# Re-plan of PSUM bank use and the step schedule for the pair-sum stage, with both batches' output accumulators kept in one bank

A Trainium2 kernel in raw Bass, reviewed for correctness before it was run.

## The reference

~~~python
import numpy as np
import jax
import jax.numpy as jnp
def _softmax(x, axis=-1):
    return jax.nn.softmax(x, axis=axis)
def _gelu(x):
    return jax.nn.gelu(x, approximate=True)
def _silu(x):
    return jax.nn.silu(x)
def _sigmoid(x):
    return jax.nn.sigmoid(x)
def _layernorm(x, axis=-1, eps=1e-05):
    m = jnp.mean(x, axis=axis, keepdims=True)
    v = jnp.var(x, axis=axis, keepdims=True)
    return (x - m) / jnp.sqrt(v + eps)
def _scatter_add(tgt, idx, src, axis=0):
    return tgt.at[idx].add(src)
def _segment_sum(src, seg, n):
    return jax.ops.segment_sum(src, seg, n)
kernel_name = 'mk_rec_standalone_d1_rec_r8_6adf0b'
def setup_inputs(seed: int=0):
    np.random.seed(seed)
    _w = jnp.asarray
    def _rec_inputs():
        import jax
        import jax.numpy as jnp
        _rk = jax.random.key(seed)
        r_x = -0.000611745 + 1.00059 * jax.random.normal(jax.random.fold_in(_rk, 1), (512, 39, 64), jnp.float32)
        return r_x
    r_x = _rec_inputs()
    def _L0_rec_setup():
        import jax, jax.numpy as jnp
        import numpy as np
        B, M, D = (1024, 39, 64)
        H1, H2 = (128, 128)
        def _cin_forward(x, Ws):
            x0 = x
            h = x
            outs = []
            for W in Ws:
                h = jnp.einsum('bid,bjd,ijh->bhd', x0, h, W)
                outs.append(h)
            out = jnp.concatenate(outs, axis=1)
            return out.sum(axis=-1)
        key = jax.random.key(seed)
        kx, k0, k1 = jax.random.split(key, 3)
        x = jax.random.normal(kx, (B, M, D), dtype=jnp.float32)
        W0 = jax.random.uniform(k0, (M, M, H1), minval=-0.05, maxval=0.05, dtype=jnp.float32)
        W1 = jax.random.uniform(k1, (M, H1, H2), minval=-0.05, maxval=0.05, dtype=jnp.float32)
        return {'x': x, 'W0': W0, 'W1': W1}
    _L0_rec_all = _L0_rec_setup()
    _L0_rec_in = {k: v for k, v in _L0_rec_all.items() if k in ('W0', 'W1')}
    del _L0_rec_all
    return {'r_x': r_x, 'L0_rec_W0': _L0_rec_in['W0'], 'L0_rec_W1': _L0_rec_in['W1']}
def reference(r_x, L0_rec_W0, L0_rec_W1):
    import jax
    import jax.numpy as jnp
    def _L0_rec_ref(x, W0, W1):
        import jax, jax.numpy as jnp
        import numpy as np
        B, M, D = (1024, 39, 64)
        H1, H2 = (128, 128)
        def _cin_forward(x, Ws):
            x0 = x
            h = x
            outs = []
            for W in Ws:
                h = jnp.einsum('bid,bjd,ijh->bhd', x0, h, W)
                outs.append(h)
            out = jnp.concatenate(outs, axis=1)
            return out.sum(axis=-1)
        return _cin_forward(x, (W0, W1))
    y = _L0_rec_ref(r_x, L0_rec_W0, L0_rec_W1)
    return y
_drawn_inputs = setup_inputs
def setup_inputs(seed=0):
    import zlib
    import numpy as np
    out = dict(_drawn_inputs(seed))
    spreads = {}
    factors = {}
    for name, (base, spread) in spreads.items():
        noise = np.random.default_rng([zlib.crc32(name.encode()), seed]).standard_normal(out[name].shape)
        drawn = base * np.exp(spread * noise) if base else spread * noise
        out[name] = jnp.asarray(drawn.astype(out[name].dtype))
    for name, factor in factors.items():
        out[name] = (out[name] * factor).astype(out[name].dtype)
    return out
~~~

## The kernel before

This version passed the check below.

~~~python
from contextlib import ExitStack
import concourse.bass as bass
from concourse import mybir
F32 = mybir.dt.float32
ALU = mybir.AluOpType
ONE = 20
PLACES = 40
H0 = list(range(20))
H1 = list(range(21, 40))
N0 = list(range(8))
P0 = list(range(8, 20))
P1 = list(range(21, 32))
N1 = list(range(32, 40))
ROWS = 32
ROW0 = (8, 0)
LIST = 230
SLOTS = 115
EXTRAS = 10
OWN = SLOTS - EXTRAS
X_MAIN = 9
X_N1 = 58
X_N0 = 68
X_WORDS = 78
X_PLACES = list(range(11, 20)) + list(range(40)) + list(range(21, 30)) + N1 + [32, 33] + N0 + [0, 1]
COPIES = 20
FOREIGN = list(range(EXTRAS, EXTRAS + 20))
def lists():
    first = [(i, (i - 9 + k) % 20) for i in range(20) for k in range(10)] + [(10 + i, i) for i in range(10)]
    second = [(21 + i, 21 + (i + k) % 19) for i in range(19) for k in range(10)]
    copies = [(20 + i, ONE) for i in range(COPIES)]
    near = [[[(n + i, n + (i + k) % 8) for i in range(8)] + [(n + i, n + i + 4) for i in range(k, k + 2)]
             for k in (0, 2)] for n in (0, 32)]
    first = near[1][0] + first + near[1][1]
    second = copies[:EXTRAS] + near[0][0] + near[0][1] + second + copies[EXTRAS:]
    assert len(first) == len(second) == LIST
    return first, second
def slot_pairs():
    first, second = lists()
    last = LIST - EXTRAS
    return [first[:SLOTS], second[:SLOTS], first[last:] + first[SLOTS:last], second[last:] + second[SLOTS:last]]
def v_tables():
    names = [("A0", l) for l in H0] + [("AN", l) for l in H0]
    names += [("B0", l) for l in H1] + [("BN", l) for l in H1] + [("BX", l) for l in N0]
    return {name: i for i, name in enumerate(names)}
def terms(which, pair):
    table = v_tables()
    a, b = pair
    both = [(a, b)] if a == b else [(a, b), (b, a)]
    if which and a in N0:
        return [(table["BX", l], m) for l, m in both]
    kept = P1 if which else P0
    return [(table["AB"[which] + ("0" if m in kept else "N"), l], m) for l, m in both]
V_ROWS = len(v_tables())
def piece(quarter, row, rows, slot, slots, row_step=1, slot_step=1):
    return quarter, range(row, row + rows * row_step, row_step), range(slot, slot + slots * slot_step, slot_step)
ONES = [[piece(0, ONE - 8, 1, EXTRAS, 105), piece(1, 0, 20, 1, 1)], [piece(2, ONE - 8, 1, EXTRAS, 105), piece(1, 0, 20, 2, 1)],
        [piece(3, ONE, 1, EXTRAS, 105), piece(1, 0, 20, 3, 1)], [piece(1, ONE, 1, FOREIGN[-1] + 1, 85), piece(1, 0, 20, 4, 2)],
        [piece(1, 0, 20, 6, 4)], [piece(3, 0, 20, 0, 5)], [piece(3, 0, 20, 5, 5)]]
NEAR = [[piece(0, 24, 8, 0, 8), piece(0, 25, 4, 8, 1, 2), piece(0, 24, 4, 9, 1, 2),
         piece(2, 24, 8, 0, 2, 1, 4), piece(2, 24, 8, 1, 2, 1, 4), piece(2, 25, 4, 2, 2, 2, 4), piece(2, 25, 4, 8, 1, 2),
         piece(2, 24, 4, 3, 2, 2, 4), piece(2, 24, 4, 9, 1, 2)]]
def height(pieces):
    return sum(len(rows) * len(slots) for _, rows, slots in pieces)
def near_rows(pair_of):
    seen, chunks = set(), []
    for pieces in NEAR:
        rows = []
        for quarter, some_rows, slots in pieces:
            for row in some_rows:
                for slot in slots:
                    a, b = pair_of[quarter][slot]
                    c = row + ROW0[quarter % 2]
                    product = tuple(sorted((a, b, c)))
                    rows.append(None if product in seen else product)
                    seen.add(product)
        chunks.append(rows)
    return chunks
IN_BANK = 4
TURNS = -(-OWN // IN_BANK) + 1
NEAR_TURN = 19
NEAR_STRIPS = [(0, strip, strip) for strip in range(4)]
def first_slot(k):
    return EXTRAS + IN_BANK * (k - (k > NEAR_TURN))
def own_slots(k):
    return [] if k == NEAR_TURN else range(first_slot(k), min(first_slot(k) + IN_BANK, SLOTS))
def mixed_order(pair_of):
    waiting = [[] for _ in range(4)]
    for quarter, steps in enumerate(waiting):
        for k in range(TURNS):
            if k == NEAR_TURN:
                for i, (chunk, _, strip) in enumerate(NEAR_STRIPS):
                    if strip == quarter:
                        steps += [[k, V_ROWS + len(N1) * i + n, chunk, N1[n], 1] for n in range(len(N1))]
                continue
            of = [terms(quarter % 2, pair_of[quarter][j]) for j in own_slots(k)]
            first = len(steps)
            for t in range(2):
                for place, some in enumerate(of):
                    if t >= len(some):
                        continue
                    row, m = some[t]
                    last = steps[-1] if len(steps) > first else None
                    if last and last[1] == row and last[2] + last[4] == place and last[3] + last[4] == m:
                        last[4] += 1
                    else:
                        steps.append([k, row, place, m, 1])
    free, now, order = [0] * 4, 0, []
    while any(waiting):
        behind = min(steps[0][0] for steps in waiting if steps)
        quarter = min((q for q in range(4) if waiting[q] and waiting[q][0][0] <= behind + 1),
                      key=lambda q: (max(free[q], now), -sum(step[4] for step in waiting[q])))
        k, row, place, m, count = waiting[quarter].pop(0)
        order.append((k, quarter, row, place, m, count))
        now = max(free[quarter], now)
        free[quarter] = now + count
    return order
def cin_kernel(nc: bass.Bass, x: bass.AP, u_list: bass.AP, w1: bass.AP, v_first: bass.AP, v_second: bass.AP,
               w0_ones: bass.AP, v_near: bass.AP, out: bass.AP):
    P, ALL_PAIRS, _ = x.shape
    HID = w1.shape[0]
    HALF = P // 2
    PAIRS = 32
    UNIT = 8
    GROUP = 4
    B = 2 * PAIRS
    BATCHES = ALL_PAIRS // PAIRS
    BATCH_UNITS = PAIRS // UNIT
    UNITS = ALL_PAIRS // UNIT
    GROUPS = ALL_PAIRS // GROUP
    BATCH_GROUPS = PAIRS // GROUP
    BANK = 512
    PROD_RING = 4
    X_RING = 6
    PROD = UNIT * 2 * LIST
    XU = UNIT * X_WORDS
    WORDS = 53120
    DIRECT = HID // 8
    PIECES = 8
    PIECE = HID // PIECES
    W1_LOADS = [(0, 1), (1, 2), (2, 4), (4, 8)]
    assert IN_BANK == BANK // HID
    NEAR_WORDS = len(NEAR_STRIPS) * len(N1) * ROWS
    CHUNKS = len(ONES) + len(NEAR)
    ITEMS = SLOTS - EXTRAS + CHUNKS
    ctx = ExitStack()
    with ctx:
        def sem(name):
            return ctx.enter_context(nc.semaphore(name))
        arena = ctx.enter_context(nc.sbuf_tensor("arena", [P, WORDS], F32))
        psum = ctx.enter_context(nc.psum_tensor("psum", [P, 8 * BANK], F32))
        used = [0]
        def take(words):
            at = used[0]
            used[0] += words
            assert used[0] <= WORDS
            return at
        def view(start, *dims, rows=(0, P)):
            return bass.AP(arena, rows[0] * WORDS + start, [[WORDS, rows[1] - rows[0]]] + [[s, n] for s, n in dims])
        def bank_view(start, *dims, rows=(0, P)):
            return bass.AP(psum, rows[0] * 8 * BANK + start,
                           [[8 * BANK, rows[1] - rows[0]]] + [[s, n] for s, n in dims])
        c0 = take(OWN * HID)
        s0 = [take(SLOTS * B) for _ in range(2)]
        take(EXTRAS * B)
        prod0 = take(PROD_RING * PROD)
        x0 = take(X_RING * XU)
        w0_ones0 = take(len(ONES) * HID)
        c_near0 = take(len(NEAR) * HID)
        mask0 = take(1)
        apart0 = take(2 * CHUNKS * B)
        stage0 = take(2 * HID)
        out_sb0 = take(2 * HID)
        v0 = apart0
        v_near0 = v0 + V_ROWS * ROWS
        assert v_near0 + NEAR_WORDS <= WORDS
        v_second0 = s0[0]
        w0_ones_second0 = v_second0 + V_ROWS * ROWS
        v_near_second0 = w0_ones_second0 + len(ONES) * HID
        assert v_near_second0 + NEAR_WORDS <= s0[1]
        w1_0 = s0[1] + EXTRAS * B
        u0 = w1_0 + PLACES * HID
        u_raw0 = u0 + 4 * OWN
        zeros0 = prod0
        assert u_raw0 + 8 * OWN <= prod0
        u_loaded = [sem(f"u_loaded{i}") for i in range(2)]
        zeros_ready = sem("zeros_ready")
        u_ready = sem("u_ready")
        w1_loaded = [sem(f"w1_loaded{i}") for i in range(len(W1_LOADS))]
        v_loaded = sem("v_loaded")
        v_ready = sem("v_ready")
        out1_loaded = sem("out1_loaded")
        out1_ready = sem("out1_ready")
        mask_cleared = sem("mask_cleared")
        mask_ready = sem("mask_ready")
        direct_filled = sem("direct_filled")
        direct_copied = sem("direct_copied")
        direct_moved = sem("direct_moved")
        near_loaded = sem("near_loaded")
        near_ready = sem("near_ready")
        mixed_filled = sem("mixed_filled")
        c_added = sem("c_added")
        x_loaded = [sem(f"x_loaded{i}") for i in range(X_RING)]
        prod_ready = sem("prod_ready")
        filled = sem("filled")
        emptied = sem("emptied")
        last_emptied = sem("last_emptied")
        apart_moved = [sem(f"apart_moved{i}") for i in range(2)]
        near_moved = [sem(f"near_moved{i}") for i in range(2)]
        batch_done = sem("batch_done")
        staged = sem("staged")
        out_ready = sem("out_ready")
        out_stored = sem("out_stored")
        PAIR_OF = slot_pairs()
        def mixed_bank(k):
            return k if k < 8 else k % 4
        COUPLES = [4, 6, 0]
        def couple(g):
            return g % 2 if g < BATCH_GROUPS else (g - BATCH_GROUPS) % 3
        def last_user(g):
            earlier = [e for e in range(g) if couple(e) == couple(g)]
            return earlier[-1] if earlier else None
        SUMS_BEHIND = {9: 0, 14: 1, 18: 2, 23: 3}
        PRODUCTS_BEHIND = {8: 2, 13: 3, 18: 4, 23: 5}
        BY_DVE = [1, 4, 6, 9, 12]
        def direct_by_dve(groups):
            return sum(i < groups for i in BY_DVE)
        def direct_by_act(groups):
            return groups - direct_by_dve(groups)
        def direct_part(i, odd, q):
            return (view(c0 + 8 * i + odd, (HID, OWN), (4, 2), (2, 2), rows=(HALF * q, HALF * q + HALF)),
                    bank_view(i % 4 * 2 * BANK + 2 * OWN * q, (2, OWN), (BANK, 2), (1, 2),
                              rows=(HALF * odd, HALF * odd + HALF)))
        LAST_BY_DVE = [GROUPS - 5, GROUPS - 3, GROUPS - 1]
        def sums_part(g, odd, q):
            n, in_batch = divmod(g, BATCH_GROUPS)
            return (view(s0[n % 2] + EXTRAS * q * B + 8 * in_batch + 4 * odd, (B, SLOTS), (2, 2), (1, 2),
                         rows=(HALF * q, HALF * q + HALF)),
                    bank_view(COUPLES[couple(g)] * BANK + 2 * SLOTS * q, (2, SLOTS), (BANK, 2), (1, 2),
                              rows=(HALF * odd, HALF * odd + HALF)))
        def wait_emptied(engine, groups):
            by_dve = sum(g < groups for g in LAST_BY_DVE)
            engine.wait_ge(emptied, groups - by_dve)
            if by_dve:
                engine.wait_ge(last_emptied, by_dve)
        def move_apart(engine, n, chunks, part=0, parts=1):
            i = 0
            moved_of = near_moved if chunks.start == len(ONES) else apart_moved
            for chunk, pieces in enumerate(ONES + NEAR):
                at = 0
                for quarter, rows, slots in pieces:
                    slot = slots.start + (SLOTS if quarter >= 2 and slots.start < EXTRAS else 0)
                    moved = len(rows) * len(slots)
                    if chunk in chunks:
                        if i % parts == part:
                            source = bass.AP(arena, (ROWS * quarter + rows.start) * WORDS + s0[n % 2] + slot * B,
                                             [[rows.step * WORDS, len(rows)], [slots.step * B, len(slots)], [1, B]])
                            engine.dma_start(view(apart0 + (CHUNKS * (n % 2) + chunk) * B, (1, B), rows=(at, at + moved)),
                                             source).then_inc(moved_of[n % 2], 16)
                        i += 1
                    at += moved
        block = ctx.enter_context(nc.Block())
        @block.sync
        def _(sp):
            def load_x(u):
                sp.dma_start(view(x0 + u % X_RING * XU, (X_WORDS, UNIT), (1, X_WORDS)),
                             x[:, u * UNIT:(u + 1) * UNIT, :]).then_inc(x_loaded[u % X_RING], 16)
            def load_w1(i):
                words = PLACES * PIECE
                p0, p1 = W1_LOADS[i]
                sp.dma_start(view(w1_0 + p0 * words, (words, p1 - p0), (1, words)), w1[:, p0:p1, :])\
                    .then_inc(w1_loaded[i], 16)
            load_w1(0)
            for which in range(2):
                sp.dma_start(view(u_raw0 + 4 * which * OWN, (1, 4 * OWN)), u_list[which]).then_inc(u_loaded[which], 16)
            sp.wait_ge(u_loaded[1], 16)
            for i in range(1, len(W1_LOADS)):
                load_w1(i)
            sp.wait_ge(w1_loaded[1], 16)
            sp.dma_start(view(v0, (1, V_ROWS * ROWS)), v_first).then_inc(v_loaded, 16)
            sp.dma_start(view(v_second0, (1, V_ROWS * ROWS)), v_second).then_inc(v_loaded, 16)
            sp.wait_ge(w1_loaded[-1], 16)
            for u in range(BATCH_UNITS):
                load_x(u)
            sp.dma_start(view(w0_ones0, (1, len(ONES) * HID)), w0_ones[0]).then_inc(out1_loaded, 16)
            sp.dma_start(view(w0_ones_second0, (1, len(ONES) * HID)), w0_ones[1]).then_inc(out1_loaded, 16)
            for half, at in enumerate((v_near0, v_near_second0)):
                sp.dma_start(view(at, (1, NEAR_WORDS)), v_near[half]).then_inc(near_loaded, 16)
            for u in range(BATCH_UNITS, X_RING):
                load_x(u)
            def gather(n):
                wait_emptied(sp, BATCH_GROUPS * (n + 1))
                if n == 0:
                    sp.wait_ge(c_added, TURNS)
                if n >= 2:
                    sp.wait_ge(batch_done, n - 1)
                move_apart(sp, n, range(len(ONES)), 0, 2 if n == BATCHES - 1 else 1)
            def store(n):
                sp.wait_ge(out_ready, n + 1)
                sp.dma_start(out[n * B:(n + 1) * B, :], view(out_sb0, (1, 2 * HID), rows=(0, HALF)))\
                    .then_inc(out_stored, 16)
            for u in range(UNITS):
                if u + X_RING < UNITS:
                    sp.wait_ge(filled, 2 * (u + 1))
                    load_x(u + X_RING)
                n, turn = divmod(u, BATCH_UNITS)
                if turn == BATCH_UNITS - 1:
                    gather(n)
                if turn == 2 and n >= 2:
                    store(n - 2)
            for n in range(BATCHES - 2, BATCHES):
                store(n)
            sp.wait_ge(out_stored, 16 * BATCHES)
        @block.vector
        def _(dve):
            add = nc.vector.tensor_tensor
            mult = nc.vector.tensor_tensor
            nc.vector.memset(view(zeros0, (1, LIST)), 0.0).then_inc(zeros_ready, 1)
            for which in range(2):
                raw, words = u_raw0 + 4 * which * OWN, 2 * OWN
                dve.wait_ge(u_loaded[which], 16)
                add(view(u0 + which * words, (1, words)), view(raw, (1, words)), view(raw + words, (1, words)), ALU.add)\
                    .then_inc(u_ready, 1)
            def products(u):
                x, to = x0 + u % X_RING * XU, prod0 + u % PROD_RING * PROD
                dve.wait_ge(x_loaded[u % X_RING], 16 * (u // X_RING + 1))
                if u >= PROD_RING:
                    dve.wait_ge(filled, 2 * (u - PROD_RING + 1))
                T, TO = (X_WORDS, UNIT), (2 * LIST, UNIT)
                second = to + LIST
                main, half = x + X_MAIN, x + X_MAIN + 21
                ends = LIST - EXTRAS
                nc.vector.tensor_copy(view(second, TO, (ends, 2), (1, EXTRAS)),
                                      view(main + 20, T, (EXTRAS, 2), (1, EXTRAS)))
                for at, near, ends in ((to, x + X_N1, ends), (second + EXTRAS, x + X_N0, EXTRAS)):
                    mult(view(at, TO, (ends, 2), (1, 8)), view(near, T, (0, 2), (1, 8)), view(near, T, (2, 2), (1, 8)),
                         ALU.mult)
                    mult(view(at + 8, TO, (ends, 2), (1, 2)), view(near, T, (2, 2), (1, 2)),
                         view(near + 4, T, (2, 2), (1, 2)), ALU.mult)
                mult(view(to + EXTRAS, TO, (10, 20), (1, 10)), view(main, T, (1, 20), (0, 10)),
                     view(x, T, (1, 20), (1, 10)), ALU.mult)
                mult(view(to + EXTRAS + 200, TO, (1, 10)), view(main + 10, T, (1, 10)), view(main, T, (1, 10)), ALU.mult)
                mult(view(second + FOREIGN[-1] + 1, TO, (10, 19), (1, 10)), view(half, T, (1, 19), (0, 10)),
                     view(half, T, (1, 19), (1, 10)), ALU.mult).then_inc(prod_ready, 1)
            def take_out(n):
                dve.wait_ge(staged, n + 1)
                if n >= 1:
                    dve.wait_ge(out_stored, 16 * n)
                add(view(out_sb0, (1, 2 * HID), rows=(0, HALF)),
                    bank_view((2 + n % 2) * BANK, (1, 2 * HID), rows=(0, HALF)),
                    view(stage0, (1, 2 * HID), rows=(0, HALF)), ALU.add).then_inc(out_ready, 1)
            for i in BY_DVE:
                dve.wait_ge(direct_filled, i + 1)
                for odd in range(2):
                    for q in range(2):
                        to, source = direct_part(i, odd, q)
                        done = nc.vector.tensor_copy(to, source)
                done.then_inc(direct_moved, 1)
                if i == 9:
                    dve.wait_ge(v_loaded, 32)
                    v = view(v0, (1, V_ROWS * ROWS))
                    add(v, v, view(v_second0, (1, V_ROWS * ROWS)), ALU.add).then_inc(v_ready, 1)
            products(0)
            products(1)
            dve.wait_ge(direct_copied, direct_by_act(DIRECT))
            dve.wait_ge(direct_moved, direct_by_dve(DIRECT))
            dve.wait_ge(mask_ready, 1)
            for k in range(TURNS):
                dve.wait_ge(mixed_filled, k + 1)
                bank = mixed_bank(k) * BANK
                if k == NEAR_TURN:
                    for chunk, part, strip in NEAR_STRIPS:
                        done = nc.vector.tensor_copy(
                            view(c_near0 + chunk * HID, (1, HID), rows=(ROWS * part, ROWS * part + ROWS)),
                            bank_view(bank + chunk * HID, (1, HID), rows=(ROWS * strip, ROWS * strip + ROWS)))
                else:
                    words = len(own_slots(k)) * HID
                    c, mixed_terms = view(c0 + (first_slot(k) - EXTRAS) * HID, (1, words)), bank_view(bank, (1, words))
                    if first_slot(k) < FOREIGN[-1]:
                        done = nc.vector.scalar_tensor_tensor(c, c, view(mask0, (1, 1)), mixed_terms, ALU.mult, ALU.add)
                    else:
                        done = add(c, c, mixed_terms, ALU.add)
                done.then_inc(c_added, 1)
                if k == 7:
                    dve.wait_ge(out1_loaded, 32)
                    w = view(w0_ones0, (1, len(ONES) * HID))
                    add(w, w, view(w0_ones_second0, (1, len(ONES) * HID)), ALU.add).then_inc(out1_ready, 1)
                    dve.wait_ge(near_loaded, 32)
                    v = view(v_near0, (1, NEAR_WORDS))
                    add(v, v, view(v_near_second0, (1, NEAR_WORDS)), ALU.add).then_inc(near_ready, 1)
                if k in PRODUCTS_BEHIND:
                    products(PRODUCTS_BEHIND[k])
            for u in range(max(PRODUCTS_BEHIND.values()) + 1, UNITS):
                n, turn = divmod(u, BATCH_UNITS)
                if turn == 1 and n >= 3:
                    take_out(n - 3)
                products(u)
            for g in LAST_BY_DVE:
                dve.wait_ge(filled, g + 1)
                for odd in range(2):
                    for q in range(2):
                        to, source = sums_part(g, odd, q)
                        done = nc.vector.tensor_copy(to, source)
                done.then_inc(last_emptied, 1)
                if g == LAST_BY_DVE[0]:
                    take_out(BATCHES - 3)
            for n in range(BATCHES - 2, BATCHES):
                take_out(n)
        @block.gpsimd
        def _(pool):
            for value, rows in ((1.0, (0, ROWS)), (0.0, (ROWS, HALF)), (1.0, (HALF, P))):
                done = nc.gpsimd.memset(view(mask0, (1, 1), rows=rows), value)
            done.then_inc(mask_cleared, 1)
            pool.wait_ge(mask_cleared, 1)
            nc.gpsimd.memset(view(mask0, (1, 1), rows=(ROWS, ROWS + len(N0))), 1.0).then_inc(mask_ready, 1)
            for n in range(BATCHES):
                wait_emptied(pool, BATCH_GROUPS * (n + 1))
                if n == 0:
                    pool.wait_ge(c_added, TURNS)
                if n >= 2:
                    pool.wait_ge(batch_done, n - 1)
                move_apart(pool, n, range(len(ONES), CHUNKS))
        @block.scalar
        def _(act):
            for i in range(DIRECT):
                if i in BY_DVE:
                    continue
                act.wait_ge(direct_filled, i + 1)
                for odd in range(2):
                    for q in range(2):
                        to, source = direct_part(i, odd, q)
                        done = nc.scalar.copy(to, source)
                done.then_inc(direct_copied, 1)
            def stage(n):
                act.wait_ge(batch_done, n + 1)
                if n >= 1:
                    act.wait_ge(out_ready, n)
                nc.scalar.copy(view(stage0, (1, 2 * HID), rows=(0, HALF)),
                               bank_view((2 + n % 2) * BANK, (1, 2 * HID), rows=(HALF, P))).then_inc(staged, 1)
            act.wait_ge(v_ready, 1)
            act.wait_ge(out1_ready, 1)
            act.wait_ge(near_ready, 1)
            for g in range(GROUPS):
                n, in_batch = divmod(g, BATCH_GROUPS)
                if in_batch == 0 and n >= 2:
                    stage(n - 2)
                if g in LAST_BY_DVE:
                    continue
                act.wait_ge(filled, g + 1)
                for odd in range(2):
                    for q in range(2):
                        to, source = sums_part(g, odd, q)
                        done = nc.scalar.copy(to, source)
                done.then_inc(emptied, 1)
            wait_emptied(act, GROUPS)
            act.wait_ge(batch_done, BATCHES - 2)
            move_apart(act, BATCHES - 1, range(len(ONES)), 1, 2)
            for n in range(BATCHES - 2, BATCHES):
                stage(n)
        @block.tensor
        def _(pe):
            pe.wait_ge(zeros_ready, 1)
            for i in range(4):
                for c in range(4):
                    nc.tensor.matmul(bank_view(7 * BANK, (1, LIST), rows=(ROWS * c, ROWS * c + ROWS)),
                                     view(zeros0, (1, ROWS)), view(zeros0, (1, LIST)), start=True, stop=True)
            for i in range(DIRECT):
                if i >= 4:
                    pe.wait_ge(direct_copied, direct_by_act(i - 3))
                    if direct_by_dve(i - 3):
                        pe.wait_ge(direct_moved, direct_by_dve(i - 3))
                for k in range(8 * i, 8 * i + 8):
                    piece, at = divmod(k, PIECE)
                    for load, (p0, _) in enumerate(W1_LOADS):
                        if at == 0 and piece == p0:
                            pe.wait_ge(w1_loaded[load], 16)
                    two, odd = divmod(k % 8, 2)
                    for which in range(2):
                        c = 2 * odd + which
                        if k == 0:
                            pe.wait_ge(u_ready, which + 1)
                        done = nc.tensor.matmul(
                            bank_view((i % 4 * 2 + two // 2) * BANK + two % 2, (2, 2 * OWN),
                                      rows=(ROWS * c, ROWS * c + ROWS)),
                            view(w1_0 + piece * PLACES * PIECE + ROW0[which] * PIECE + at, (PIECE, ROWS)),
                            view(u0 + which * 2 * OWN, (1, 2 * OWN)), start=True, stop=True)
                done.then_inc(direct_filled, 1)
            def mixed_bank_free(k):
                if k < 8:
                    pe.wait_ge(direct_copied, direct_by_act(DIRECT - 4 + k // 2 + 1))
                    pe.wait_ge(direct_moved, direct_by_dve(DIRECT - 4 + k // 2 + 1))
                else:
                    pe.wait_ge(c_added, k - 8 + 1 if k < 12 else k - 4 + 1)
            def sums(g):
                u, turn = divmod(g, 2)
                before = last_user(g)
                if before is not None:
                    wait_emptied(pe, before + 1)
                else:
                    pe.wait_ge(c_added, COUPLES[couple(g)] + 2 if g < BATCH_GROUPS else TURNS)
                if turn == 0:
                    pe.wait_ge(prod_ready, u + 1)
                for m in range(2):
                    for odd in range(2):
                        pair = GROUP * turn + 2 * odd + m
                        for r in range(2):
                            rows = (HALF * r, HALF * r + HALF)
                            for which in range(2):
                                c = 2 * odd + which
                                done = nc.tensor.matmul(
                                    bank_view((COUPLES[couple(g)] + r) * BANK + m, (2, LIST),
                                              rows=(ROWS * c, ROWS * c + ROWS)),
                                    view(x0 + u % X_RING * XU + pair * X_WORDS + X_MAIN + ROW0[which], (1, ROWS), rows=rows),
                                    view(prod0 + u % PROD_RING * PROD + pair * 2 * LIST + which * LIST, (1, LIST), rows=rows),
                                    start=True, stop=True)
                done.then_inc(filled, 1)
            def weigh(item):
                n, i = divmod(item, ITEMS)
                at = (2 + n % 2) * BANK
                if i == 0:
                    wait_emptied(pe, BATCH_GROUPS * (n + 1))
                    if n == 0:
                        pe.wait_ge(c_added, TURNS)
                    if n >= 2:
                        pe.wait_ge(out_ready, n - 1)
                if i < SLOTS - EXTRAS:
                    j, side = EXTRAS + i, item % 2
                    nc.tensor.matmul(bank_view(at + HID, (1, HID), rows=(HALF * side, HALF * side + HALF)),
                                     view(s0[n % 2] + j * B, (1, B)), view(c0 + (j - EXTRAS) * HID, (1, HID)),
                                     start=i < 2, stop=True, skip_group_check=True)
                    return
                if i == SLOTS - EXTRAS:
                    if n == 0:
                        pe.wait_ge(out1_ready, 1)
                    pe.wait_ge(apart_moved[n % 2], 16 * sum(len(pieces) for pieces in ONES) * (n // 2 + 1))
                    pe.wait_ge(near_moved[n % 2], 16 * sum(len(pieces) for pieces in NEAR) * (n // 2 + 1))
                chunk = i - (SLOTS - EXTRAS)
                side, rows = item % 2, (0, height((ONES + NEAR)[chunk]))
                near = chunk >= len(ONES)
                w = c_near0 + (chunk - len(ONES)) * HID if near else w0_ones0 + chunk * HID
                done = nc.tensor.matmul(
                    bank_view(at + HID if near else at, (1, HID), rows=(HALF * side, HALF * side + HALF)),
                    view(apart0 + (CHUNKS * (n % 2) + chunk) * B, (1, B), rows=rows), view(w, (1, HID), rows=rows),
                    start=False, stop=True, skip_group_check=True)
                if i == ITEMS - 1:
                    done.then_inc(batch_done, 1)
            pe.wait_ge(v_ready, 1)
            order = mixed_order(PAIR_OF)
            last_step = {step[0]: i for i, step in enumerate(order)}
            banks_begun, quarters_begun = set(), set()
            for i, (k, c, row, place, m, count) in enumerate(order):
                if k not in banks_begun:
                    mixed_bank_free(k)
                    if k == NEAR_TURN:
                        pe.wait_ge(near_ready, 1)
                    banks_begun.add(k)
                done = nc.tensor.matmul(
                    bank_view(mixed_bank(k) * BANK + place * HID, (1, count * HID), rows=(ROWS * c, ROWS * c + ROWS)),
                    view(v0 + row * ROWS, (1, ROWS)),
                    view(w1_0 + m * PIECE, (PIECE, count), (PLACES * PIECE, PIECES), (1, PIECE)),
                    start=(k, c) not in quarters_begun, stop=True, skip_group_check=True)
                quarters_begun.add((k, c))
                if i == last_step[k]:
                    done.then_inc(mixed_filled, 1)
                    if k in SUMS_BEHIND:
                        sums(2 * SUMS_BEHIND[k])
                        sums(2 * SUMS_BEHIND[k] + 1)
            LEAD = {15: 10, 18: 10, 21: 6}
            weighed = 0
            for g in range(BATCH_GROUPS, GROUPS):
                sums(g)
                behind = g - BATCH_GROUPS + 1
                if behind % len(COUPLES) == 0:
                    until = ITEMS * behind // BATCH_GROUPS + LEAD.get(behind % (3 * BATCH_GROUPS), 0)
                    if behind % BATCH_GROUPS:
                        until -= until % 2
                    for item in range(weighed, until):
                        weigh(item)
                    weighed = until
            for item in range(weighed, ITEMS * BATCHES):
                weigh(item)
def kernel(r_x, L0_rec_W0, L0_rec_W1):
    import numpy as _np
    import concourse.bacc as _bacc
    from concourse import mybir as _mybir
    from concourse.bass_utils import run_bass_kernel_spmd as _run
    x, w0, w1 = (_np.asarray(a) for a in (r_x, L0_rec_W0, L0_rec_W1))
    batch, fields, dim = x.shape
    hid = w0.shape[2]
    f32 = _np.float32
    def field(place):
        return place if place < ONE else place - 1
    by_row = x.reshape(batch // 4, 2, 2, fields, dim).transpose(1, 4, 0, 2, 3).reshape(2 * dim, batch // 2, fields)
    places = _np.ones((2 * dim, batch // 2, PLACES), f32)
    for p in H0 + H1:
        places[:, :, p] = by_row[:, :, field(p)]
    w1_places = _np.zeros((hid, PLACES, w1.shape[2]), f32)
    for p in H0 + H1:
        w1_places[:, p] = w1[field(p)]
    pairs = slot_pairs()
    u_list = _np.zeros((2, hid, 2, 2 * OWN), f32)
    for quarter in range(4):
        for j, (a, b) in enumerate(pairs[quarter][EXTRAS:]):
            u_list[quarter % 2, :, 0, quarter // 2 * OWN + j] = w0[field(a), field(b)]
            if a != b:
                u_list[quarter % 2, :, 1, quarter // 2 * OWN + j] = w0[field(b), field(a)]
    w0_ones = _np.zeros((2, 128, len(ONES), hid), f32)
    for i, pieces in enumerate(ONES):
        at = 0
        for quarter, rows, slots in pieces:
            for r in rows:
                for slot in slots:
                    a, b = pairs[quarter][slot]
                    b = r + ROW0[quarter % 2] if b == ONE else b
                    w0_ones[0, at, i] = w0[field(a), field(b)]
                    if a != b:
                        w0_ones[1, at, i] = w0[field(b), field(a)]
                    at += 1
    v = _np.zeros((2, hid, V_ROWS, ROWS), f32)
    for (name, l), row in v_tables().items():
        which = "AB".index(name[0])
        own, far, near, kept = (H1, H0, N0, P1) if which else (H0, H1, N1, P0)
        for r in range(ROWS):
            c = r + ROW0[which]
            if c == ONE:
                continue
            if name[1] == "X":
                full, single = c in near and (c - l) % 2 == 1, False
            elif c in far:
                full, single = True, False
            else:
                full = name[1] == "N" and c in kept and (l not in kept or c > l)
                single = name[1] == "N" and c == l
            if full or single:
                v[0, :, row, r] = w0[field(l), field(c)]
            if full:
                v[1, :, row, r] = w0[field(c), field(l)]
    near = near_rows(pairs)
    v_near = _np.zeros((2, hid, len(NEAR_STRIPS), len(N1), ROWS), f32)
    for i, (chunk, part, _) in enumerate(NEAR_STRIPS):
        for r, product in enumerate(near[chunk][ROWS * part:ROWS * part + ROWS]):
            for m in set(product or ()):
                a, b = (product[t] for t in range(3) if t != product.index(m))
                v_near[0, :, i, m - N1[0], r] = w0[field(a), field(b)]
                if a != b:
                    v_near[1, :, i, m - N1[0], r] = w0[field(b), field(a)]
    w1_pieces = w1_places.reshape(hid, PLACES, 8, -1).transpose(0, 2, 1, 3)
    laid_out = (("x", places[:, :, X_PLACES]), ("u_list", u_list.reshape(2, hid, -1)), ("w1", w1_pieces.reshape(hid, 8, -1)),
                ("v_first", v[0].reshape(hid, -1)), ("v_second", v[1].reshape(hid, -1)),
                ("w0_ones", w0_ones.reshape(2, 128, -1)), ("v_near", v_near.reshape(2, hid, -1)))
    nc = _bacc.Bacc("TRN2", target_bir_lowering=False, num_devices=1)
    arrays, args = {}, []
    for name, a in laid_out:
        a = _np.ascontiguousarray(a)
        arrays[f"in_{name}"] = a
        args.append(nc.dram_tensor(f"in_{name}", a.shape, _mybir.dt.from_np(a.dtype), kind="ExternalInput").ap())
    out_shape = (batch, w0.shape[2] + w1.shape[2])
    args.append(nc.dram_tensor("out", out_shape, _mybir.dt.float32, kind="ExternalOutput").ap())
    cin_kernel(nc, *args)
    r = _run(nc, [arrays], core_ids=[0])
    return r.results[0]["out"]
~~~

## The change

The change frees a PSUM bank by keeping the output accumulators of two successive batches in the two halves of bank 2. The freed bank 3 serves as a seventh bank for the pair sums: every seventh group is computed in two halves there, between whole groups that keep rotating over the three bank couples. A `STEPS` table replaces the group number as the unit that `filled`, `emptied` and `last_emptied` count. The spread of `weigh` items over the sums is redone in turns of four steps, so that PE waits less for evacuation.

~~~diff
--- before.py
+++ after.py
@@ -213,12 +213,21 @@
         PAIR_OF = slot_pairs()
         def mixed_bank(k):
             return k if k < 8 else k % 4
         COUPLES = [4, 6, 0]
-        def couple(g):
-            return g % 2 if g < BATCH_GROUPS else (g - BATCH_GROUPS) % 3
-        def last_user(g):
-            earlier = [e for e in range(g) if couple(e) == couple(g)]
+        OUT_BANK, HALF_BANK = 2, 3
+        TURN = 4
+        SECOND_HALF_AT = [2, 2, 2, 2, 0, 1, 1, 2]
+        STEPS = [(g, None, g % 2) for g in range(BATCH_GROUPS)]
+        for i, at in enumerate(SECOND_HALF_AT):
+            g = BATCH_GROUPS + 7 * i
+            STEPS += [(g + c, None, c) for c in range(3)] + [(g + 3, 0, None)]
+            whole = [(g + 4 + c, None, c) for c in range(3)]
+            STEPS += whole[:at] + [(g + 3, 1, None)] + whole[at:]
+        def steps_of(groups):
+            return 1 + max(i for i, step in enumerate(STEPS) if step[0] < groups)
+        def last_user(i):
+            earlier = [e for e in range(i) if STEPS[e][2] == STEPS[i][2]]
             return earlier[-1] if earlier else None
         SUMS_BEHIND = {9: 0, 14: 1, 18: 2, 23: 3}
         PRODUCTS_BEHIND = {8: 2, 13: 3, 18: 4, 23: 5}
         BY_DVE = [1, 4, 6, 9, 12]
@@ -230,17 +239,21 @@
             return (view(c0 + 8 * i + odd, (HID, OWN), (4, 2), (2, 2), rows=(HALF * q, HALF * q + HALF)),
                     bank_view(i % 4 * 2 * BANK + 2 * OWN * q, (2, OWN), (BANK, 2), (1, 2),
                               rows=(HALF * odd, HALF * odd + HALF)))
         LAST_BY_DVE = [GROUPS - 5, GROUPS - 3, GROUPS - 1]
-        def sums_part(g, odd, q):
+        def sums_part(step, odd, q):
+            g, half, some_couple = step
             n, in_batch = divmod(g, BATCH_GROUPS)
-            return (view(s0[n % 2] + EXTRAS * q * B + 8 * in_batch + 4 * odd, (B, SLOTS), (2, 2), (1, 2),
-                         rows=(HALF * q, HALF * q + HALF)),
-                    bank_view(COUPLES[couple(g)] * BANK + 2 * SLOTS * q, (2, SLOTS), (BANK, 2), (1, 2),
-                              rows=(HALF * odd, HALF * odd + HALF)))
-        def wait_emptied(engine, groups):
-            by_dve = sum(g < groups for g in LAST_BY_DVE)
-            engine.wait_ge(emptied, groups - by_dve)
+            at = s0[n % 2] + EXTRAS * q * B + 8 * in_batch + 4 * odd
+            to_rows, rows = (HALF * q, HALF * q + HALF), (HALF * odd, HALF * odd + HALF)
+            if half is None:
+                return (view(at, (B, SLOTS), (2, 2), (1, 2), rows=to_rows),
+                        bank_view(COUPLES[some_couple] * BANK + 2 * SLOTS * q, (2, SLOTS), (BANK, 2), (1, 2), rows=rows))
+            return (view(at + half, (B, SLOTS), (2, 2), rows=to_rows),
+                    bank_view(HALF_BANK * BANK + 2 * SLOTS * q, (2, SLOTS), (1, 2), rows=rows))
+        def wait_emptied(engine, steps):
+            by_dve = sum(step[0] in LAST_BY_DVE for step in STEPS[:steps])
+            engine.wait_ge(emptied, steps - by_dve)
             if by_dve:
                 engine.wait_ge(last_emptied, by_dve)
         def move_apart(engine, n, chunks, part=0, parts=1):
             i = 0
@@ -287,9 +300,9 @@
                 sp.dma_start(view(at, (1, NEAR_WORDS)), v_near[half]).then_inc(near_loaded, 16)
             for u in range(BATCH_UNITS, X_RING):
                 load_x(u)
             def gather(n):
-                wait_emptied(sp, BATCH_GROUPS * (n + 1))
+                wait_emptied(sp, steps_of(BATCH_GROUPS * (n + 1)))
                 if n == 0:
                     sp.wait_ge(c_added, TURNS)
                 if n >= 2:
                     sp.wait_ge(batch_done, n - 1)
@@ -299,9 +312,9 @@
                 sp.dma_start(out[n * B:(n + 1) * B, :], view(out_sb0, (1, 2 * HID), rows=(0, HALF)))\
                     .then_inc(out_stored, 16)
             for u in range(UNITS):
                 if u + X_RING < UNITS:
-                    sp.wait_ge(filled, 2 * (u + 1))
+                    sp.wait_ge(filled, steps_of(2 * (u + 1)))
                     load_x(u + X_RING)
                 n, turn = divmod(u, BATCH_UNITS)
                 if turn == BATCH_UNITS - 1:
                     gather(n)
@@ -323,9 +336,9 @@
             def products(u):
                 x, to = x0 + u % X_RING * XU, prod0 + u % PROD_RING * PROD
                 dve.wait_ge(x_loaded[u % X_RING], 16 * (u // X_RING + 1))
                 if u >= PROD_RING:
-                    dve.wait_ge(filled, 2 * (u - PROD_RING + 1))
+                    dve.wait_ge(filled, steps_of(2 * (u - PROD_RING + 1)))
                 T, TO = (X_WORDS, UNIT), (2 * LIST, UNIT)
                 second = to + LIST
                 main, half = x + X_MAIN, x + X_MAIN + 21
                 ends = LIST - EXTRAS
@@ -345,9 +358,9 @@
                 dve.wait_ge(staged, n + 1)
                 if n >= 1:
                     dve.wait_ge(out_stored, 16 * n)
                 add(view(out_sb0, (1, 2 * HID), rows=(0, HALF)),
-                    bank_view((2 + n % 2) * BANK, (1, 2 * HID), rows=(0, HALF)),
+                    bank_view(OUT_BANK * BANK + n % 2 * 2 * HID, (1, 2 * HID), rows=(0, HALF)),
                     view(stage0, (1, 2 * HID), rows=(0, HALF)), ALU.add).then_inc(out_ready, 1)
             for i in BY_DVE:
                 dve.wait_ge(direct_filled, i + 1)
                 for odd in range(2):
@@ -393,16 +406,18 @@
                 n, turn = divmod(u, BATCH_UNITS)
                 if turn == 1 and n >= 3:
                     take_out(n - 3)
                 products(u)
-            for g in LAST_BY_DVE:
-                dve.wait_ge(filled, g + 1)
+            for i, step in enumerate(STEPS):
+                if step[0] not in LAST_BY_DVE:
+                    continue
+                dve.wait_ge(filled, i + 1)
                 for odd in range(2):
                     for q in range(2):
-                        to, source = sums_part(g, odd, q)
+                        to, source = sums_part(step, odd, q)
                         done = nc.vector.tensor_copy(to, source)
                 done.then_inc(last_emptied, 1)
-                if g == LAST_BY_DVE[0]:
+                if step[0] == LAST_BY_DVE[0]:
                     take_out(BATCHES - 3)
             for n in range(BATCHES - 2, BATCHES):
                 take_out(n)
         @block.gpsimd
@@ -412,9 +427,9 @@
             done.then_inc(mask_cleared, 1)
             pool.wait_ge(mask_cleared, 1)
             nc.gpsimd.memset(view(mask0, (1, 1), rows=(ROWS, ROWS + len(N0))), 1.0).then_inc(mask_ready, 1)
             for n in range(BATCHES):
-                wait_emptied(pool, BATCH_GROUPS * (n + 1))
+                wait_emptied(pool, steps_of(BATCH_GROUPS * (n + 1)))
                 if n == 0:
                     pool.wait_ge(c_added, TURNS)
                 if n >= 2:
                     pool.wait_ge(batch_done, n - 1)
@@ -434,25 +449,28 @@
                 act.wait_ge(batch_done, n + 1)
                 if n >= 1:
                     act.wait_ge(out_ready, n)
                 nc.scalar.copy(view(stage0, (1, 2 * HID), rows=(0, HALF)),
-                               bank_view((2 + n % 2) * BANK, (1, 2 * HID), rows=(HALF, P))).then_inc(staged, 1)
+                               bank_view(OUT_BANK * BANK + n % 2 * 2 * HID, (1, 2 * HID), rows=(HALF, P))).then_inc(staged, 1)
             act.wait_ge(v_ready, 1)
             act.wait_ge(out1_ready, 1)
             act.wait_ge(near_ready, 1)
-            for g in range(GROUPS):
-                n, in_batch = divmod(g, BATCH_GROUPS)
-                if in_batch == 0 and n >= 2:
-                    stage(n - 2)
-                if g in LAST_BY_DVE:
+            batches_begun = 0
+            for i, step in enumerate(STEPS):
+                n = step[0] // BATCH_GROUPS
+                if n == batches_begun:
+                    batches_begun += 1
+                    if n >= 2:
+                        stage(n - 2)
+                if step[0] in LAST_BY_DVE:
                     continue
-                act.wait_ge(filled, g + 1)
+                act.wait_ge(filled, i + 1)
                 for odd in range(2):
                     for q in range(2):
-                        to, source = sums_part(g, odd, q)
+                        to, source = sums_part(step, odd, q)
                         done = nc.scalar.copy(to, source)
                 done.then_inc(emptied, 1)
-            wait_emptied(act, GROUPS)
+            wait_emptied(act, len(STEPS))
             act.wait_ge(batch_done, BATCHES - 2)
             move_apart(act, BATCHES - 1, range(len(ONES)), 1, 2)
             for n in range(BATCHES - 2, BATCHES):
                 stage(n)
@@ -489,36 +507,37 @@
                     pe.wait_ge(direct_copied, direct_by_act(DIRECT - 4 + k // 2 + 1))
                     pe.wait_ge(direct_moved, direct_by_dve(DIRECT - 4 + k // 2 + 1))
                 else:
                     pe.wait_ge(c_added, k - 8 + 1 if k < 12 else k - 4 + 1)
-            def sums(g):
+            def sums(i):
+                g, half, some_couple = STEPS[i]
                 u, turn = divmod(g, 2)
-                before = last_user(g)
+                before = last_user(i)
                 if before is not None:
                     wait_emptied(pe, before + 1)
                 else:
-                    pe.wait_ge(c_added, COUPLES[couple(g)] + 2 if g < BATCH_GROUPS else TURNS)
-                if turn == 0:
+                    pe.wait_ge(c_added, COUPLES[some_couple] + 2 if g < BATCH_GROUPS else TURNS)
+                if turn == 0 and not half:
                     pe.wait_ge(prod_ready, u + 1)
-                for m in range(2):
+                for m in range(2) if half is None else [half]:
                     for odd in range(2):
                         pair = GROUP * turn + 2 * odd + m
                         for r in range(2):
                             rows = (HALF * r, HALF * r + HALF)
+                            at = HALF_BANK * BANK + r if half is not None else (COUPLES[some_couple] + r) * BANK + m
                             for which in range(2):
                                 c = 2 * odd + which
                                 done = nc.tensor.matmul(
-                                    bank_view((COUPLES[couple(g)] + r) * BANK + m, (2, LIST),
-                                              rows=(ROWS * c, ROWS * c + ROWS)),
+                                    bank_view(at, (2, LIST), rows=(ROWS * c, ROWS * c + ROWS)),
                                     view(x0 + u % X_RING * XU + pair * X_WORDS + X_MAIN + ROW0[which], (1, ROWS), rows=rows),
                                     view(prod0 + u % PROD_RING * PROD + pair * 2 * LIST + which * LIST, (1, LIST), rows=rows),
                                     start=True, stop=True)
                 done.then_inc(filled, 1)
             def weigh(item):
                 n, i = divmod(item, ITEMS)
-                at = (2 + n % 2) * BANK
+                at = OUT_BANK * BANK + n % 2 * 2 * HID
                 if i == 0:
-                    wait_emptied(pe, BATCH_GROUPS * (n + 1))
+                    wait_emptied(pe, steps_of(BATCH_GROUPS * (n + 1)))
                     if n == 0:
                         pe.wait_ge(c_added, TURNS)
                     if n >= 2:
                         pe.wait_ge(out_ready, n - 1)
@@ -563,20 +582,17 @@
                     done.then_inc(mixed_filled, 1)
                     if k in SUMS_BEHIND:
                         sums(2 * SUMS_BEHIND[k])
                         sums(2 * SUMS_BEHIND[k] + 1)
-            LEAD = {15: 10, 18: 10, 21: 6}
-            weighed = 0
-            for g in range(BATCH_GROUPS, GROUPS):
-                sums(g)
-                behind = g - BATCH_GROUPS + 1
-                if behind % len(COUPLES) == 0:
-                    until = ITEMS * behind // BATCH_GROUPS + LEAD.get(behind % (3 * BATCH_GROUPS), 0)
-                    if behind % BATCH_GROUPS:
-                        until -= until % 2
-                    for item in range(weighed, until):
-                        weigh(item)
-                    weighed = until
+            LEAD = {1: 10, 2: 8, 3: 5, 4: 4, 8: 7, 9: 4, 10: 6, 11: 4}
+            weighed, turns = 0, (len(STEPS) - BATCH_GROUPS) // TURN
+            for t in range(turns):
+                for i in range(BATCH_GROUPS + TURN * t, BATCH_GROUPS + TURN * t + TURN):
+                    sums(i)
+                until = ITEMS * (BATCHES - 1) * (t + 1) // turns + LEAD.get(t, 0)
+                for item in range(weighed, until):
+                    weigh(item)
+                weighed = until
             for item in range(weighed, ITEMS * BATCHES):
                 weigh(item)
 def kernel(r_x, L0_rec_W0, L0_rec_W1):
     import numpy as _np
~~~

## The check

The check is the build for the chip, then a run in the instruction-level simulator with its race detector on. The run must end, and the outputs must be finite and agree with the reference within bounds. The ways it can end:

A. it passes
B. a data race: two accesses to the same memory (SBUF, PSUM or DRAM) that nothing orders, a PSUM bank conflict among them
C. a semaphore race: a wait that different increments can meet, or an increment or clear that is not ordered with a wait and can change what the wait sees
D. deadlock or hang: instructions wait on each other for ever, whether the build finds the cycle, the simulator stops, or the run times out
E. NaN or inf turns up in an output or on the way
F. wrong values: finite, but they differ from the reference by more than the check allows
G. a read of memory that was never written or still holds another tile's data, or an access out of bounds
H. the build refuses the kernel: no space, an operand or instruction that the hardware rules do not allow, or a check of the builder such as low-precision accumulation
I. the chip stops the program with an error

## The review, before the run

**Step table.** There are 8 early steps, then 8 blocks of 8 steps, so 72 steps for 64 groups. Each delayed second half stays in its batch. Batch 4 is steps 35–44 (39b at 44), batch 5 is 45–53 (46b at 53), batch 6 is 54–62, and batch 7 is 63–71. `steps_of(8*(n+1))` therefore gives 8, 17, 26, 35, 45, 54, 63 and 72. The trigger `n == batches_begun` fires once per batch.

**Counts.** PE increments `filled` once per step. ACT increments `emptied` for 69 steps, and DVE increments `last_emptied` for steps 66, 68 and 71. `wait_emptied` subtracts exactly the DVE steps in `STEPS[:steps]`. Each semaphore has one incrementing engine.

**Half steps.**
- PE writes `HALF_BANK * BANK + r` with step 2, and the last column is 459, inside the bank.
- The copy reads `(2, SLOTS), (1, 2)` into `at + half` with `(2, 2)`, so the destination column is 2r+m, as in the whole step.
- `last_user` matches on `None`, so half b waits for half a to be emptied. The first half (step 11) waits `c_added` 28, after the last mixed use of bank 3.
- `COUPLES[None]` is never evaluated in either conditional.
- `turn == 0 and not half` waits for products on whole steps and first halves.

**Rings.** `load_x(u + 6)` and `products(u)` wait on `steps_of(...)`, which covers a delayed half. Products of u need groups below 2u-6. The steps up to that point need only earlier products, so there is no cycle.

**Deadlock over `stage`.** ACT blocks before steps 17, 26, 35, 45, 54 and 63 until batches 0–5 are weighed.
- The last items are 112, 225, 338, 451, 564 and 677, in turns 2, 4, 6, 9, 11 and 13.
- PE has then issued sums through steps 19, 27, 35, 47, 55 and 63.
- The previous users of those banks are always before the blocked step; for example 45, 46 and 47 reuse banks of 40, 41 and 42.
- `out_ready` for item 226 comes from `take_out(0)`, after `products(12)`, which needs `filled` 19; turn 2 reaches 20.
- The tail also closes: step 71 needs step 66 from DVE, which needs only `filled` 67.

**Accumulator bits in bank 2.** `start=i < 2` clears bits over the whole bank for both partition halves, so batch n+1 clears batch n's bits. Batch n is complete by then, since items run in order, and data survive a clear. The `start=False` columns at `at` find clear bits and overwrite. The Trainium skill, "PSUM — Partial Sum Buffer", says `first_mm` clears bits and not data. The older sums already rely on this, because m=1 starts in the bank holding m=0.

**Same columns in bank 2.** Batch n reuses the columns of n-2 only after `pe.wait_ge(out_ready, n - 1)`. That wait follows both ACT's `stage` and DVE's `take_out`.

**s0 and apart0.** ACT writes `s0[n % 2]` after `batch_done` n-1. DVE's late steps follow `filled`, which PE raises after batch 5 is weighed. Gathers keep their old waits.

**Least trusted place.** Bank 2 is now shared between PE and the readers. After item 112 PE goes straight to item 113, in the other columns of the same bank and of the partitions that `stage(0)` reads. ACT's `stage(0)` starts on that same `batch_done`, and nothing orders the two. `take_out(n)` against the writes of batch n+1 has the same shape. No byte overlaps, but the PSUM page calls a shared bank and quadrant a collision on silicon.

In bank 3 the r=0 and r=1 matmuls are different row tiles writing the same quadrants, where the whole step uses separate banks. That is a second hardware hazard of the same kind. If the detector works per bank, the first of these fails the run. If it works on addresses, both are clean.

The split by m and the tuned `LEAD` table suggest that this schedule has been run for timing. That favours a detector that accepts it, but it is weak evidence.

**Numerics.** The same products and weights are summed in the same per-batch order, so the fp32 result should not move materially.

Chances: A 62, B 28, C 1, D 3, E 1, F 2, G 1, H 1, I 1.

Forecast: A

## The result

The version failed with a data race.

~~~text
PsumBankConflict: PSUM bank conflict (core 0): PE WRITE(psum) and the earlier PE WRITE(psum) both use PSUM bank 3, partitions 0-31, and nothing orders them: the earlier instruction is PE instruction #1039 and engine PE is only synchronized with PE instructions through #990. PSUM collision: two Tensor Engine matmuls from different row tiles (stationary operands at SBUF partitions 0 and 64, tiling mode 64x32) write the same PSUM bank quadrant (partitions 0-31 and 0-31) without ordering. The PE array runs different row tiles of one tiling mode concurrently; on trn2 this is NRT error 1004 (PSUM_COLLISION) at 4 or more fp32 columns per matmul and silently wrong sums at 1-2 columns. Order the two with a semaphore wait, or put them on different banks. (neuron-cc's scheduler fences such pairs, in a pass concourse does not run; Tile serializes the accesses to each PSUM bank.)
Prior Instruction I-2352 :  PE Matmult wait:S[c_added]>=28 out=[dt.float32@psum_set+1536:[[4096, 32], [2, 230]]] in=[dt.float32@arena_set+34320:[[53120, 64], [1, 230]], dt.float32@arena_set+46969:[[53120, 64], [1, 32]]] start_tensor_calc=True stop_tensor_calc=True tile_size=(64, 32) tile_position=(0, 0) 
Current Instruction I-2354 :  PE Matmult out=[dt.float32@psum_set+1537:[[4096, 32], [2, 230]]] in=[dt.float32@arena_set+3434000:[[53120, 64], [1, 230]], dt.float32@arena_set+3446649:[[53120, 64], [1, 32]]] start_tensor_calc=True stop_tensor_calc=True tile_size=(64, 32) tile_position=(64, 0) 
~~~

## Why

**The fault.** A half step sends the products of both row halves of the SBUF operands to one PSUM bank:

`at = HALF_BANK * BANK + r if half is not None else (COUPLES[some_couple] + r) * BANK + m`

For a whole step, `r` selects the bank of the couple, so r=0 and r=1 never meet in a bank. For a half step, `r` only shifts the start by one fp32 word inside bank 3. The operands still come from `rows = (HALF * r, HALF * r + HALF)`, so r=0 uses the row tile at SBUF partition 0 and r=1 the one at partition 64. The output partitions depend on `c` alone, so both values of `r` write the same quadrants.

**The message, counted out.** The first half step is `STEPS[11]`, which is `(11, 0, None)`: eight early steps, three whole steps, then this one. No earlier step uses bank 3, so it waits for `c_added` at `TURNS`. OWN is 105, so TURNS is 27 + 1 = 28, which matches the printed `wait:S[c_added]>=28`.

Group 11 gives u=5 and turn=1. With odd=0 and m=0, pair is 4. The product address is 28800 + 3680 + 4·460 = 34320, and the x address is 43520 + 5·624 + 4·78 + 17 = 46969. Both match I-2352.

The loop order is r, then `which`. The first matmul is r=0, c=0 at word 1536, the second is r=0, c=1, and the third is r=1, c=0 at word 1537. The third is I-2354: its product operand starts at 64·53120 + 34320 = 3434000, and its tile position is (64, 0).

No wait lies between the first and the third, and only the last matmul of the step carries `then_inc(filled, 1)`. The words do not overlap, since the output step is 2 and the starts differ by 1. The detector judges by bank, quadrant and row tile, so disjoint words do not help.

**What is not the cause.** The step counts, `steps_of`, `wait_emptied`, the evacuation views and the `LEAD` table play no part in the message. The second half waits for the evacuation of the previous half through `last_user`, so the conflict lies inside each half step.

**Smallest repair for the reported pair (not run).** In a half step, put `r` outside `odd`. Let the last r=0 matmul increment a new semaphore, and have PE wait for that count before the first r=1 matmul. There are 16 half steps, so the count runs from 1 to 16. This orders the writes of the two row tiles, at the price of a PE stall in every half step. Separate banks are not available: couples hold 0–1 and 4–7, bank 2 holds the outputs, and bank 3 is the one in question.

**What the evidence does not settle.** The run stopped at this pair, so nothing later was tested. Bank 2 now holds two successive batches. `weigh` item 112 raises `batch_done`, and item 113 writes the same bank and partitions that ACT's `stage(0)` may read. Nothing orders the two.

Changing the wait to `pe.wait_ge(out_ready, n)` for n ≥ 1 is not a drop-in answer. At item 226, PE has issued 28 steps. DVE reaches `take_out(1)` only after `products(16)`, which waits for `filled` at `steps_of(26)` = 31. By this count that wait would deadlock. The only arrangement shown to pass both concerns is the earlier one, with output batches alternating between banks 2 and 3 and no half steps.

## On a chip

Yes. The tool message states that such a pair raises NRT error 1004 on trn2 at four or more fp32 columns per matmul, and these write 230. The Trainium skill, "PSUM — Partial Sum Buffer", reports the same measurement for two TensorE writes from different row tiles into one bank and quadrant.

## The review in hindsight

The review named the exact cause: "In bank 3 the r=0 and r=1 matmuls are different row tiles writing the same quadrants, where the whole step uses separate banks." It then forecast A.

Both sentences "If the detector works per bank, the first of these fails the run. If it works on addresses, both are clean." leave the row-tile pair out as a cause of failure, and the forecast then leaned to addresses, although ending B of the check lists "a PSUM bank conflict among them". The review treated the whole question as bank against address and tied the row-tile pair to the bank 2 readers as "a second hardware hazard of the same kind". The row-tile rule is separate. It concerns two PE writes with no other engine involved, and the pair is certain in all 16 half steps.

The other prop was "The split by m and the tuned `LEAD` table suggest that this schedule has been run for timing." Tuned constants show nothing about the check.

The old code pointed the other way. Its `(COUPLES[couple(g)] + r) * BANK + m` kept each bank to one row tile, and the new line drops that separation in half steps with no wait in its place.

## What to carry to other kernels

When a change packs matmul outputs into fewer PSUM banks, list for each bank and 32-partition quadrant which row tiles write it, taking the row tile from the start partition of the stationary operand. Two different row tiles of one tiling mode may not write the same bank and quadrant without a wait or an explicit drain between them. Program order on PE and disjoint columns are not enough. When an index used to select a bank becomes a column offset, ask what that bank separation was protecting.
